# A change to a kernel

A Trainium2 kernel in Tile for eight cores. Each change is traced through the code before it is run; then its result is given, and at the end why.

## The inputs

From the reference program:

~~~python
kernel_name = 'mk_sandwich_d1_jaxref_r8_5f4898'
~~~

The reference program's inputs, by name, type and shape, before any split over the cores:

~~~text
L0_attn_hidden_states: bfloat16 [8, 256, 256]
L0_attn_in_proj_w: bfloat16 [10304, 256]
L0_attn_conv_w: bfloat16 [6144, 4]
L0_attn_conv_b: bfloat16 [6144]
L0_attn_dt_bias: bfloat16 [64]
L0_attn_A_log: bfloat16 [64]
L0_attn_D: bfloat16 [64]
L0_attn_norm_w: bfloat16 [4096]
L0_attn_out_proj_w: bfloat16 [256, 4096]
L0_ffn_gate_w: bfloat16 [8, 256]
L0_ffn_expert_fc1: bfloat16 [8, 176, 256]
L0_ffn_expert_fc2: bfloat16 [8, 176, 256]
L0_ffn_expert_proj: bfloat16 [8, 256, 176]
L0_ffn_shared_fc1: bfloat16 [704, 256]
L0_ffn_shared_fc2: bfloat16 [704, 256]
L0_ffn_shared_proj: bfloat16 [256, 704]
L0_ffn_shared_gate_w: bfloat16 [1, 256]
~~~

## The kernel

This version passes the check below.

~~~python
import concourse.bass as bass
import concourse.tile as tile
from concourse import mybir
from concourse.masks import make_identity
from concourse.kernels.custom_comms.mesh import (
    tile_mesh_allgather_device,
    tile_mesh_alltoall_device,
)
ACT = mybir.ActivationFunctionType
ALU = mybir.AluOpType
BF = mybir.dt.bfloat16
F32 = mybir.dt.float32
ALL = ("core_a", "core_b", "hbm")
GROUPS = [list(range(8))]
EPS = 1e-5
NB, L, HID = 8, 256, 256
H_LOC, P_HD = 8, 64
CH = H_LOC * P_HD
NPH = 4
BPP = NB // NPH
F_E, F_S = 176, 88
NCH = 17
def input_shard_spec():
    return {
        "L0_attn_dt_bias": (ALL,),
        "L0_attn_A_log": (ALL,),
        "L0_attn_D": (ALL,),
        "L0_attn_norm_w": (ALL,),
        "L0_attn_out_proj_w": (None, ALL),
        "L0_ffn_expert_fc1": (ALL, None, None),
        "L0_ffn_expert_fc2": (ALL, None, None),
        "L0_ffn_expert_proj": (None, ALL, None),
        "L0_ffn_shared_fc1": (ALL, None),
        "L0_ffn_shared_fc2": (ALL, None),
        "L0_ffn_shared_proj": (ALL, None),
    }
def bc(ap, axis, n):
    a = ap.unsqueeze(axis)
    shape = list(a.shape)
    shape[axis] = n
    return a.to_broadcast(shape)
class Kernel:
    def __init__(self, tc, ins, outs):
        self.tc, self.nc = tc, tc.nc
        self.i = {k.replace("L0_attn_", "").replace("L0_ffn_", ""): v for k, v in ins.items()}
        self.out = outs[0]
    def loads(self):
        nc, i, c = self.nc, self.i, self.cp
        pid = nc.partition_id()
        x = i["hidden_states"]
        self.xin = [c.tile([128, 4, HID], BF, name=f"xin{p}") for p in range(NPH)]
        def load_x(p, eng):
            eng.dma_start(
                out=self.xin[p][:],
                in_=x[BPP * p : BPP * (p + 1)].rearrange("b (j p) c -> p (b j) c", p=128),
            )
        w, cw, cb = i["in_proj_w"], i["conv_w"], i["conv_b"]
        self.wnat = c.tile([128, 10, HID], BF, name="wnat")
        self.wdt_nat = c.tile([8, HID], BF, name="wdt_nat")
        self.cw = c.tile([128, 6, 4], BF, name="cw")
        self.small = c.tile([128, 3, 8], BF, name="small_in")
        load_x(0, nc.sync)
        load_x(1, nc.sync)
        nc.scalar.dma_start(
            out=self.wnat[:, 8:10, :],
            in_=w[8192:10240, :].rearrange("(n r) c -> r n c", n=2)[bass.ds(pid * 128, 128)],
        )
        nc.sync.dma_start(
            out=self.wnat[:, 0:4, :],
            in_=w[bass.ds(4096 + pid * 512, 512), :].rearrange("(a p) c -> p a c", p=128),
        )
        nc.scalar.dma_start(
            out=self.cw[:, 4:6, :],
            in_=cw[4096:6144, :].rearrange("(n r) k -> r n k", n=2)[bass.ds(pid * 128, 128)],
        )
        nc.scalar.dma_start(
            out=self.cw[:, 0:4, :],
            in_=cw[bass.ds(pid * 512, 512), :].rearrange("(a p) k -> p a k", p=128),
        )
        nc.sync.dma_start(out=self.wdt_nat[:], in_=w[bass.ds(10240 + pid * 8, 8), :])
        for n, key in enumerate(("dt_bias", "A_log", "D")):
            nc.scalar.dma_start(out=self.small[:, n, :], in_=i[key][:].partition_broadcast(128))
        nc.sync.dma_start(out=self.brow[0:1, 0:CH], in_=cb[bass.ds(pid * 512, 512)].unsqueeze(0))
        nc.sync.dma_start(
            out=self.brow[0:1, CH : CH + 256].rearrange("o (n r) -> o n r", n=2),
            in_=cb[4096:6144].rearrange("(n r) -> n r", n=2)[:, bass.ds(pid * 128, 128)].unsqueeze(0),
        )
        nc.sync.dma_start(
            out=self.wnat[:, 4:8, :],
            in_=w[bass.ds(pid * 512, 512), :].rearrange("(a p) c -> p a c", p=128),
        )
        for p in range(2, NPH):
            load_x(p, nc.sync)
        self.wo_nat = c.tile([128, 2, CH], BF, name="wo_nat")
        nc.sync.dma_start(
            out=self.wo_nat[:], in_=i["out_proj_w"].rearrange("(a p) c -> p a c", p=128)
        )
        self.nw_in = c.tile([128, 4], BF, name="nw_in")
        nc.sync.dma_start(out=self.nw_in[:], in_=i["norm_w"][:].rearrange("(a p) -> p a", p=128))
        self.fcn = c.tile([88, 2, 3, HID], BF, name="fcn")
        for w_, (e, s) in enumerate((("expert_fc1", "shared_fc1"), ("expert_fc2", "shared_fc2"))):
            nc.sync.dma_start(
                out=self.fcn[:, w_, 0:2, :], in_=i[e][0].rearrange("(a p) c -> p a c", p=88)
            )
            nc.sync.dma_start(out=self.fcn[:, w_, 2, :], in_=i[s][:, :])
        self.prn = self.work.tile([32, 2112], BF, name="f_hh", bufs=2)
        nc.sync.dma_start(
            out=self.prn[:, 0:1408].rearrange("p (e f) -> p e f", e=8),
            in_=i["expert_proj"].rearrange("e c f -> c e f"),
        )
        nc.sync.dma_start(out=self.prn[:, 1408:2112], in_=i["shared_proj"][:, :])
        self.gnat = c.tile([9, HID], BF, name="gnat")
        nc.sync.dma_start(out=self.gnat[0:8, :], in_=i["gate_w"][:, :])
        nc.sync.dma_start(out=self.gnat[8:9, :], in_=i["shared_gate_w"][:, :])
        self.xres = c.tile([64, NPH, HID], BF, name="xres")
        xr = x.rearrange("(p n) l c -> n l p c", n=2)
        for n in range(2):
            nc.sync.dma_start(
                out=self.xres[32 * n : 32 * n + 32], in_=xr[n][bass.ds(pid * 32, 32)],
            )
    def consts(self):
        nc, c = self.nc, self.cp
        self.mhalf = c.tile([128, 4], F32, name="mhalf")
        nc.vector.memset(self.mhalf[:], -0.5)
        self.ident = c.tile([128, 128], BF, name="ident")
        make_identity(nc, self.ident[:])
        self.RL = c.tile([128, 8, 3, 4, 32], BF, name="RL")
        nc.gpsimd.memset(self.RL[:], 0.0)
        nc.gpsimd.memset(self.RL[:, :, 0, :, 6:9], 1.0)
        nc.gpsimd.memset(self.RL[:, :, 1, :, 0:3], 1.0)
        nc.gpsimd.memset(self.RL[:, :, 2, :, 3:6], 1.0)
        self.hnT = c.tile([128, 2, NB, L], BF, name="hnT")
        self.brow = c.tile([128, CH + 256], BF, name="brow")
        nc.vector.memset(self.brow[:], 0.0)
        self.orow = c.tile([128, 512], BF, name="orow")
        nc.vector.memset(self.orow[:], 0.0)
        nc.vector.memset(self.orow[0:1, :], 1.0)
        self.xraw = c.tile([128, 4, BPP, 3 + L], BF, name="xraw")
        nc.vector.memset(self.xraw[:, :, :, 0:3], 0.0)
        self.bcraw = c.tile([128, 2, BPP, 3 + L], BF, name="bcraw")
        nc.vector.memset(self.bcraw[:, :, :, 0:3], 0.0)
        lnw = c.tile([128, 1], F32, name="lnw")
        nc.scalar.activation(out=lnw[:], in_=self.mhalf[:, 0:1], func=ACT.Exp)
    def consts2(self):
        nc, c = self.nc, self.cp
        self.tri = c.tile([128, 128], F32, name="tri")
        nc.gpsimd.memset(self.tri[:], 1.0)
        nc.gpsimd.affine_select(
            out=self.tri[:], in_=self.tri[:], compare_op=ALU.is_ge, fill=0.0,
            base=0, pattern=[[1, 128]], channel_multiplier=-1,
        )
        self.ones32 = c.tile([128, 128], F32, name="ones32")
        nc.gpsimd.memset(self.ones32[:], 1.0)
        self.negr = c.tile([128, 4, 128], BF, name="negr")
        nc.gpsimd.memset(self.negr[0:32], 0.0)
        nc.gpsimd.affine_select(
            out=self.negr[0:32], in_=self.negr[0:32], compare_op=ALU.is_ge, fill=-1e30,
            base=0, pattern=[[32, 4], [-1, 128]], channel_multiplier=1,
        )
        for q in range(1, 4):
            nc.vector.tensor_copy(out=self.negr[32 * q : 32 * q + 32], in_=self.negr[0:32])
        self.onesb = c.tile([128, 32], BF, name="onesb")
        nc.gpsimd.memset(self.onesb[:], 1.0)
        self.meancol = c.tile([128, 1], BF, name="meancol")
        nc.gpsimd.memset(self.meancol[:], 1.0 / (32 * 4096))
    def consts3(self):
        nc, c = self.nc, self.cp
        self.sel = c.tile([9, 2112], BF, name="sel")
        nc.gpsimd.memset(self.sel[:], 1.0)
        e = self.sel[:, 0:1408]
        nc.gpsimd.affine_select(
            out=e, in_=e, compare_op=ALU.is_ge, fill=0.0, base=0,
            pattern=[[1, 1408]], channel_multiplier=-F_E,
        )
        nc.gpsimd.affine_select(
            out=e, in_=e, compare_op=ALU.is_gt, fill=0.0, base=F_E,
            pattern=[[-1, 1408]], channel_multiplier=F_E,
        )
        s = self.sel[:, 1408:2112]
        nc.gpsimd.affine_select(
            out=s, in_=s, compare_op=ALU.is_ge, fill=0.0, base=-8,
            pattern=[[0, 704]], channel_multiplier=1,
        )
    def small_consts(self):
        nc, c = self.nc, self.cp
        self.negA = c.tile([128, 8], F32, name="negA")
        ea = c.tile([128, 8], F32, name="ea")
        nc.scalar.activation(out=ea[:], in_=self.small[:, 1, :], func=ACT.Exp)
        nc.vector.tensor_scalar_mul(out=self.negA[:], in0=ea[:], scalar1=-1.0)
        self.dtb = c.tile([128, 8], F32, name="dtb")
        nc.vector.tensor_copy(out=self.dtb[:], in_=self.small[:, 0, :])
    def small_consts2(self):
        nc, c = self.nc, self.cp
        dh = c.tile([128, 8], F32, name="dh")
        nc.vector.tensor_scalar_mul(out=dh[:], in0=self.small[:, 2, :], scalar1=0.5)
        self.DI = c.tile([128, 8, 128], BF, name="DI")
        nc.gpsimd.tensor_tensor(
            out=self.DI[:], in0=bc(self.ident[:], 1, 8), in1=bc(dh[:], 2, 128), op=ALU.mult
        )
        self.nw = c.tile([128, 4], F32, name="nw")
        nc.vector.tensor_scalar_mul(out=self.nw[:], in0=self.nw_in[:], scalar1=0.5)
    def wtrans(self, name, src, n, tag, eng):
        nc = self.nc
        t = self.cp.tile([128, 2, n * 128], BF, name=name)
        ps = self.ps.tile([128, 2, n * 128], BF, name="g", bufs=4)
        for k in range(2):
            for a in range(n):
                nc.tensor.transpose(
                    out=ps[:, k, a * 128 : (a + 1) * 128],
                    in_=self.wnat[:, src + a, k * 128 : (k + 1) * 128], identity=self.ident[:],
                )
        eng(out=t[:], in_=ps[:])
        return t
    def conv_taps(self):
        nc, c = self.nc, self.cp
        self.dg = c.tile([128, 6, 4, 128], BF, name="dg")
        for a in (4, 5, 0, 1, 2, 3):
            (nc.gpsimd if a < 4 else nc.vector).tensor_tensor(
                out=self.dg[:, a], in0=bc(self.ident[:], 1, 4), in1=bc(self.cw[:, a, :], 2, 128), op=ALU.mult
            )
    def dt_weights(self):
        nc, c = self.nc, self.cp
        self.wdt = c.tile([128, 2, 8], BF, name="wdt")
        ps = self.ps.tile([128, 2, 8], BF, name="g", bufs=4)
        for k in range(2):
            nc.tensor.transpose(
                out=ps[:, k, :], in_=self.wdt_nat[:, k * 128 : (k + 1) * 128], identity=self.ident[0:8, 0:8]
            )
        nc.vector.tensor_copy(out=self.wdt[:], in_=ps[:])
    def out_weights(self):
        nc, c = self.nc, self.cp
        self.wo = c.tile([128, 4, HID], BF, name="wo")
        ps = self.ps.tile([128, 4, HID], BF, name="g", bufs=4)
        for ct in range(4):
            for a in range(2):
                nc.tensor.transpose(
                    out=ps[:, ct, a * 128 : (a + 1) * 128],
                    in_=self.wo_nat[:, a, ct * 128 : (ct + 1) * 128], identity=self.ident[:],
                )
        for ct in range(4):
            nc.vector.tensor_scalar(
                out=self.wo[:, ct, :], in0=ps[:, ct, :], scalar1=self.nw[:, ct : ct + 1], scalar2=None,
                op0=ALU.mult,
            )
    def ffn_weights(self):
        tc, nc, c = self.tc, self.nc, self.cp
        mE = c.tile([128, 4, F_E], BF, name="mE")
        mS = c.tile([128, 4, F_S], BF, name="mS")
        for w in range(2):
            ps = self.ps.tile([128, 2, 3, 88], BF, name="g", bufs=4)
            for k in range(2):
                for a in range(3):
                    nc.tensor.transpose(
                        out=ps[:, k, a, :], in_=self.fcn[:, w, a, k * 128 : (k + 1) * 128],
                        identity=self.ident[0:88, 0:88],
                    )
            nc.vector.tensor_copy(
                out=mE[:, 2 * w : 2 * w + 2, :], in_=ps[:, :, 0:2, :].rearrange("p k a f -> p k (a f)")
            )
            nc.scalar.copy(out=mS[:, 2 * w : 2 * w + 2, :], in_=ps[:, :, 2, :])
        mP = c.tile([128, NCH, 32], BF, name="mP")
        ps = self.ps.tile([128, NCH, 32], BF, name="g", bufs=4)
        for a in range(NCH):
            n = min(128, 2112 - a * 128)
            nc.tensor.transpose(
                out=ps[0:n, a, :], in_=self.prn[:, a * 128 : a * 128 + n], identity=self.ident[0:32, 0:32]
            )
        nc.vector.memset(mP[:, NCH - 1, :], 0.0)
        nc.scalar.copy(out=mP[:, 0 : NCH - 1, :], in_=ps[:, 0 : NCH - 1, :])
        nc.vector.tensor_copy(out=mP[0:64, NCH - 1, :], in_=ps[0:64, NCH - 1, :])
        self.gT = c.tile([128, 2, 9], BF, name="gT")
        ps = self.ps.tile([128, 2, 10], BF, name="g", bufs=4)
        for k in range(2):
            nc.tensor.transpose(
                out=ps[:, k, 0:9], in_=self.gnat[:, k * 128 : (k + 1) * 128], identity=self.ident[0:9, 0:9]
            )
        nc.vector.tensor_copy(out=self.gT[:], in_=ps[:, :, 0:9])
        self.fE = c.tile([128, 4, 8, F_E], BF, name="fE")
        self.fS = c.tile([128, 4, 8, F_S], BF, name="fS")
        self.pr = c.tile([128, 8, NCH * 32], BF, name="pr")
        with tc.collective(
            replica_groups=GROUPS, shared_outs=[self.fE[:], self.fS[:], self.pr[:]], sems=1
        ) as cc:
            (recv,) = cc.sems
            n = 0
            for dst, src, pat in (
                (self.fE, mE[:], "R p w f -> S p w R f"),
                (self.fS, mS[:], "R p w f -> S p w R f"),
                (self.pr, mP[:].rearrange("p a c -> p (a c)"), "R p f -> S p R f"),
            ):
                cc.remote_dma_broadcast_einops(dst[:], src, remote_sem=recv, repeat=pat)
                n += 16
            cc.wait_inc(recv, n, acquire=[self.fE[:], self.fS[:], self.pr[:]])
    def rstd(self, out, var):
        nc = self.nc
        n = out.shape[1]
        t = self.work.tile([out.shape[0], n], F32, name=f"rstd{n}", bufs=4)
        nc.vector.tensor_scalar_add(out=t[:], in0=var, scalar1=EPS)
        nc.gpsimd.tensor_tensor(out=out, in0=t[:], in1=self.mhalf[0 : out.shape[0], 0:n], op=ALU.pow)
    def ln_in(self, p):
        nc, w = self.nc, self.work
        st = w.tile([128, 4, 6], F32, name="st", bufs=2)
        mv = w.tile([128, 4, 2], F32, name="mv", bufs=2)
        rs = w.tile([128, 4], F32, name="rs", bufs=2)
        hn = w.tile([128, 4, HID], BF, name="hn", bufs=2)
        xin = self.xin[p]
        for t in range(4):
            nc.vector.bn_stats(out=st[:, t, :], in_=xin[:, t, :])
        for t in range(4):
            nc.vector.bn_aggr(out=mv[:, t, :], in_=st[:, t, :])
        self.rstd(rs[:], mv[:, :, 1])
        yield
        for t in range(4):
            nc.vector.tensor_scalar(
                out=hn[:, t, :], in0=xin[:, t, :], scalar1=mv[:, t, 0:1], scalar2=rs[:, t : t + 1],
                op0=ALU.subtract, op1=ALU.mult,
            )
        yield
        ps = self.ps.tile([128, 2, 4, 128], BF, name="g", bufs=4)
        for k in range(2):
            for t in range(4):
                nc.tensor.transpose(
                    out=ps[:, k, t, :], in_=hn[:, t, k * 128 : (k + 1) * 128], identity=self.ident[:]
                )
        nc.vector.tensor_copy(
            out=self.hnT[:, :, BPP * p : BPP * (p + 1), :],
            in_=ps[:].rearrange("p k (b j) i -> p k b (j i)", b=BPP),
        )
        yield
    def silu2(self, out, ps):
        nc = self.nc
        th = self.work.tile(list(ps.shape), F32, name="th", bufs=3)
        nc.scalar.activation(out=th[:], in_=ps, func=ACT.Tanh, scale=0.5)
        nc.vector.scalar_tensor_tensor(out=out, in0=th[:], scalar=1.0, in1=ps, op0=ALU.add, op1=ALU.mult)
    def gtile(self, p, shape, early=False):
        if early and p == 0:
            return self.ps.tile(shape, F32, name="d", bufs=4)
        return self.ps.tile(shape, F32, name="g", bufs=4)
    def project(self, p, w, lo, early=False):
        ps = self.gtile(p, [128, BPP, L], early)
        for k in range(2):
            self.nc.tensor.matmul(
                out=ps[:], lhsT=w[:, k, lo : lo + 128], rhs=self.hnT[:, k, BPP * p : BPP * (p + 1), :],
                start=(k == 0), stop=(k == 1),
            )
        return ps
    def stage_bc(self, p):
        nc, w = self.nc, self.work
        bcT = self.P[p]["bcT"] = w.tile([128, 2, BPP, L], BF, name="bcT", bufs=2)
        raw = self.bcraw
        for n in range(2):
            ps = self.project(p, self.wbc, n * 128, True)
            nc.scalar.copy(out=raw[:, n, :, 3 : 3 + L], in_=ps[:])
            yield
        for n in range(2):
            ps = self.gtile(p, [128, BPP, L])
            nc.tensor.matmul(
                out=ps[:].rearrange("p b i -> p (b i)"), lhsT=self.brow[:, CH + n * 128 : CH + (n + 1) * 128],
                rhs=self.orow[:], start=True, stop=False,
            )
            for tap in range(4):
                nc.tensor.matmul(
                    out=ps[:], lhsT=self.dg[:, 4 + n, tap], rhs=raw[:, n, :, tap : tap + L], start=False, stop=(tap == 3)
                )
            self.silu2(bcT[:, n], ps[:])
            yield
    def stage_x(self, p):
        nc, w = self.nc, self.work
        xs = self.P[p]["xs"] = w.tile([128, 2, BPP, CH], BF, name="xs", bufs=2)
        raw = self.xraw
        for ct in range(4):
            ps = self.project(p, self.wx, ct * 128, True)
            (nc.vector.tensor_copy if ct % 2 else nc.scalar.copy)(out=raw[:, ct, :, 3 : 3 + L], in_=ps[:])
            yield
        for b in range(BPP):
            for jt in range(2):
                ps = self.gtile(p, [128, 4, 128])
                nc.tensor.matmul(
                    out=ps[:].rearrange("p a c -> p (a c)"), lhsT=self.orow[:, 0:128], rhs=self.brow[:, 0:CH], start=True, stop=False
                )
                for ct in range(4):
                    for tap in range(4):
                        nc.tensor.matmul(
                            out=ps[:, ct], lhsT=raw[:, ct, b, jt * 128 + tap : jt * 128 + tap + 128],
                            rhs=self.dg[:, ct, tap], start=False, stop=(ct == 3 and tap == 3),
                        )
                self.silu2(xs[:, jt, b, :], ps[:].rearrange("p a c -> p (a c)"))
                yield
    def stage_z(self, p):
        sz = self.P[p]["sz"] = self.work.tile([128, 4, BPP, L], BF, name="sz", bufs=2)
        for ct in range(4):
            ps = self.project(p, self.wz, ct * 128)
            self.silu2(sz[:, ct], ps[:])
            yield
    def dt_pair(self, u):
        nc, c, w = self.nc, self.cp, self.work
        nt = 4 * BPP
        ps = self.ps.tile([128, nt, 8], F32, name="g", bufs=4)
        for n in range(2):
            for jt in range(2):
                for b in range(BPP):
                    t = (n * 2 + jt) * BPP + b
                    for k in range(2):
                        nc.tensor.matmul(
                            out=ps[:, t, :],
                            lhsT=self.hnT[:, k, BPP * (2 * u + n) + b, jt * 128 : jt * 128 + 128],
                            rhs=self.wdt[:, k, :], start=(k == 0), stop=(k == 1),
                        )
        sh = [128, nt, 8]
        v = w.tile(sh, F32, name="dt_v", bufs=1)
        nc.vector.tensor_tensor(out=v[:], in0=ps[:], in1=bc(self.dtb[:], 1, nt), op=ALU.add)
        na = w.tile(sh, F32, name="dt_na", bufs=1)
        nc.vector.scalar_tensor_tensor(out=na[:], in0=v[:], scalar=-1.0, in1=v[:], op0=ALU.mult, op1=ALU.min)
        e = w.tile(sh, F32, name="dt_e", bufs=1)
        nc.scalar.activation(out=e[:], in_=na[:], func=ACT.Exp)
        l = w.tile(sh, F32, name="dt_l", bufs=1)
        nc.scalar.activation(out=l[:], in_=e[:], func=ACT.Ln, bias=1.0)
        dt = w.tile(sh, F32, name="dt", bufs=1)
        nc.vector.scalar_tensor_tensor(out=dt[:], in0=v[:], scalar=0.0, in1=l[:], op0=ALU.max, op1=ALU.add)
        dA = self.dA[u] = c.tile(sh, F32, name=f"dA{u}")
        nc.vector.tensor_tensor(out=dA[:], in0=dt[:], in1=bc(self.negA[:], 1, nt), op=ALU.mult)
        dth = self.dth[u] = c.tile(sh, F32, name=f"dth{u}")
        nc.vector.tensor_scalar_mul(out=dth[:], in0=dt[:], scalar1=0.5)
    def decay(self, p):
        nc, w, P = self.nc, self.work, self.P[p]
        RL = self.RL
        if p % 2 == 0:
            dA5 = self.dA[p // 2][:].rearrange("p (u j b) h -> p u j b h", u=2, j=2)
            cs = self.ps.tile([128, 2, 2, BPP, 8], F32, name="g", bufs=4)
            nc.tensor.matmul(out=cs[:, :, 0], lhsT=self.tri[:], rhs=dA5[:, :, 0], start=True, stop=True)
            nc.tensor.matmul(out=cs[:, :, 1], lhsT=self.tri[:], rhs=dA5[:, :, 1], start=True, stop=False)
            nc.tensor.matmul(out=cs[:, :, 1], lhsT=self.ones32[:], rhs=dA5[:, :, 0], start=False, stop=True)
            Rv = RL[:, :, 0, :, 0:6].rearrange("p t q (s n) -> p t q s n", s=2)
            def part(n):
                return Rv[:, :, :, :, n]
            csv = cs[:].rearrange("p u j b (q s) -> p (u j b) q s", s=2)
            r1 = w.tile([128, 8, 4, 2], F32, name="r1", bufs=1)
            r2 = w.tile([128, 8, 4, 2], F32, name="r2", bufs=1)
            nc.vector.tensor_copy(out=part(0), in_=csv)
            nc.vector.tensor_tensor(out=r1[:], in0=csv, in1=part(0), op=ALU.subtract)
            nc.vector.tensor_copy(out=part(1), in_=r1[:])
            nc.vector.tensor_tensor(out=r2[:], in0=r1[:], in1=part(1), op=ALU.subtract)
            nc.vector.tensor_copy(out=part(2), in_=r2[:])
            for s in range(2):
                nc.vector.tensor_scalar_mul(
                    out=RL[:, :, 1 + s, :, 6:9], in0=RL[:, :, 0, :, 3 * s : 3 * s + 3], scalar1=-1.0
                )
        yield
        RLT = P["RLT"] = w.tile([128, BPP, 3, 2, 128], BF, name="RLT", bufs=2)
        for b in range(BPP):
            pt = self.ps.tile([128, 3, 2, 128], BF, name="g", bufs=4)
            for kind in range(3):
                for jt in range(2):
                    nc.tensor.transpose(
                        out=pt[:, kind, jt, :],
                        in_=RL[:, (p % 2) * 4 + jt * BPP + b, kind].rearrange("p q c -> p (q c)"), identity=self.ident[:],
                    )
            nc.vector.tensor_copy(out=RLT[:, b], in_=pt[:])
            yield
    def mix(self, p):
        nc, w, P = self.nc, self.work, self.P[p]
        bcT = P["bcT"]
        CB = P["CB"] = w.tile([128, BPP, 3, 128], BF, name="cb", bufs=2)
        for b in range(BPP):
            ps = self.ps.tile([128, 3, 128], F32, name="g", bufs=4)
            nc.tensor.matmul(
                out=ps[:, 0:2, :], lhsT=bcT[:, 0, b, 0:128], rhs=bcT[:, 1, b, :], start=True, stop=True
            )
            nc.tensor.matmul(
                out=ps[:, 2, :], lhsT=bcT[:, 0, b, 128:256], rhs=bcT[:, 1, b, 128:256], start=True, stop=True
            )
            nc.scalar.mul(out=CB[:, b], in_=ps[:], mul=0.25)
            yield
        xdt = P["xdt"] = w.tile([128, 2, BPP, CH], BF, name="xdt", bufs=2)
        for b in range(BPP):
            for jt in range(2):
                nc.gpsimd.tensor_tensor(
                    out=xdt[:, jt, b, :].rearrange("p (h e) -> p h e", h=8),
                    in0=P["xs"][:, jt, b, :].rearrange("p (h e) -> p h e", h=8),
                    in1=bc(self.dth[p // 2][:, ((p % 2) * 2 + jt) * BPP + b, :], 2, P_HD), op=ALU.mult,
                )
            yield
    def stage_b(self, p):
        nc, w, P = self.nc, self.work, self.P[p]
        RLT, CB = P["RLT"], P["CB"]
        M1, M0 = [], {}
        d = [self.ps.tile([128, BPP, 2, 128], F32, name="d", bufs=4) for _ in range(4)]
        for b in range(BPP):
            for s in range(2):
                for q in range(4):
                    r = slice(32 * q, 32 * q + 9)
                    nc.tensor.matmul(
                        out=d[q][:, b, s, :], lhsT=RLT[r, b, 1 + s, 1, :], rhs=RLT[r, b, 0, 1, :],
                        start=(b == 0 and s == 0), stop=False,
                    )
        for i in range(4):
            for q in range(4):
                r = slice(32 * q, 32 * q + 32)
                nc.tensor.matmul(
                    out=d[q][:].rearrange("p b s i -> p (b s) i")[:, :, 32 * i : 32 * i + 32],
                    lhsT=self.negr[r, i, :], rhs=bc(self.ident[r, r], 1, 4), start=False, stop=(i == 3),
                )
        for q in range(4):
            e = w.tile([128, BPP, 2, 128], BF, name="E", bufs=4)
            nc.scalar.activation(out=e[:], in_=d[q][:], func=ACT.Exp)
            m = w.tile([128, BPP, 2, 128], BF, name="M1", bufs=4)
            nc.vector.tensor_tensor(out=m[:], in0=e[:], in1=bc(CB[:, :, 2, :], 2, 2), op=ALU.mult)
            M1.append(m)
        yield
        y2 = w.tile([128, 4, BPP, L], BF, name="y2", bufs=1)
        yg = w.tile([128, 4, BPP, L], BF, name="yg", bufs=1)
        def decays(b):
            M0[b] = []
            d = [self.ps.tile([128, 2, L], F32, name="d", bufs=4) for _ in range(4)]
            for s in range(2):
                for q in range(4):
                    r = slice(32 * q, 32 * q + 9)
                    nc.tensor.matmul(
                        out=d[q][:, s, :], lhsT=RLT[r, b, 1 + s, 0, :],
                        rhs=RLT[r, b, 0].rearrange("p j i -> p (j i)"), start=(s == 0), stop=False,
                    )
            for i in range(4):
                for q in range(4):
                    r = slice(32 * q, 32 * q + 32)
                    nc.tensor.matmul(
                        out=d[q][:, :, 32 * i : 32 * i + 32],
                        lhsT=self.negr[r, i, :], rhs=bc(self.ident[r, r], 1, 2), start=False, stop=(i == 3),
                    )
            for q in range(4):
                e = w.tile([128, 2, L], BF, name="E", bufs=4)
                nc.scalar.activation(out=e[:], in_=d[q][:], func=ACT.Exp)
                m = w.tile([128, 2, L], BF, name="M0", bufs=8)
                nc.vector.tensor_tensor(
                    out=m[:], in0=e[:], in1=bc(CB[:, b, 0:2, :].rearrange("p j i -> p (j i)"), 1, 2), op=ALU.mult
                )
                M0[b].append(m)
        def outputs(b, cp):
            xs, xdt, sz = P["xs"], P["xdt"], P["sz"]
            yp = self.ps.tile([128, 2, L], F32, name="g", bufs=4)
            for cc in range(2):
                ct = 2 * cp + cc
                for n in range(4):
                    for s in range(2):
                        h = 2 * ct + s
                        hc = slice(h * P_HD, (h + 1) * P_HD)
                        o = yp[64 * s : 64 * s + 64, cc, :]
                        if n == 0:
                            nc.tensor.matmul(out=o, lhsT=xdt[:, 0, b, hc], rhs=M0[b][ct][:, s, :], start=True, stop=False)
                        elif n == 1:
                            nc.tensor.matmul(out=o[:, 128:256], lhsT=xdt[:, 1, b, hc], rhs=M1[ct][:, b, s, :], start=False, stop=False)
                        else:
                            jt = n - 2
                            nc.tensor.matmul(
                                out=o[:, jt * 128 : jt * 128 + 128], lhsT=xs[:, jt, b, hc], rhs=self.DI[:, h, :],
                                start=False, stop=(jt == 1),
                            )
            nc.scalar.activation(out=y2[:, 2 * cp : 2 * cp + 2, b, :], in_=yp[:], func=ACT.Square)
            nc.vector.tensor_tensor(
                out=yg[:, 2 * cp : 2 * cp + 2, b, :], in0=yp[:], in1=sz[:, 2 * cp : 2 * cp + 2, b, :], op=ALU.mult
            )
        for b in range(BPP):
            decays(b)
            yield
        for b in range(BPP):
            for cp in range(2):
                outputs(b, cp)
                yield
        pay = w.tile([128, 8, 3, BPP, 32], BF, name="pay", bufs=1)
        for c in range(3):
            ps = self.ps.tile([128, BPP, L], F32, name="g", bufs=4)
            for ct in range(4):
                if c < 2:
                    nc.tensor.matmul(
                        out=ps[:], lhsT=self.wo[:, ct, c * 128 : (c + 1) * 128], rhs=yg[:, ct], start=(ct == 0), stop=(ct == 3)
                    )
                else:
                    nc.tensor.matmul(
                        out=ps[32 * ct : 32 * ct + 32], lhsT=self.onesb[:], rhs=y2[:, ct], start=True, stop=True
                    )
            dst = pay[:, :, c].rearrange("p r b t -> p b r t")
            src = ps[:].rearrange("p b (r t) -> p b r t", t=32)
            if c == 0:
                nc.vector.tensor_copy(out=dst, in_=src)
            else:
                nc.scalar.copy(out=dst, in_=src)
            yield
        rx = P["rx"] = self.work.tile([128, 8, 3 * BPP * 32], BF, name="rx", bufs=3)
        tile_mesh_alltoall_device(
            self.tc, rx[:], pay[:].rearrange("p r c b t -> p r (c b t)"), replica_groups=GROUPS
        )
    def ffn(self, phases):
        nc, w = self.nc, self.work
        T = 64 * len(phases)
        ps = self.ps.tile([T, HID + 1], F32, name="g", bufs=4)
        for n, p in enumerate(phases):
            v = self.P[p]["rx"][:].rearrange("p s (c t) -> p s c t", c=3)
            tp = slice(64 * n, 64 * n + 64)
            for c in range(3):
                for s in range(8):
                    o = ps[tp, c * 128 : (c + 1) * 128] if c < 2 else ps[tp, 256:257]
                    nc.tensor.matmul(
                        out=o, lhsT=v[:, s, c, :], rhs=self.ident[:] if c < 2 else self.meancol[:],
                        start=(s == 0), stop=(s == 7),
                    )
            if n + 1 < len(phases):
                yield
        st = w.tile([T, 6], F32, name="f_st", bufs=2)
        mv = w.tile([T, 2], F32, name="f_mv", bufs=2)
        ve = w.tile([T, 1], F32, name="f_ve", bufs=2)
        nc.vector.tensor_scalar(
            out=ve[:], in0=ps[:, 256:257], scalar1=EPS, scalar2=EPS, op0=ALU.add, op1=ALU.mult
        )
        nc.vector.bn_stats(out=st[:], in_=ps[:, 0:HID])
        nc.vector.bn_aggr(out=mv[:], in_=st[:])
        nc.vector.tensor_tensor(out=ve[:], in0=ve[:], in1=mv[:, 1:2], op=ALU.add)
        ra = w.tile([T, 1], F32, name="f_ra", bufs=2)
        nc.gpsimd.tensor_tensor(out=ra[:], in0=ve[:], in1=self.mhalf[0:T, 0:1], op=ALU.pow)
        x1 = w.tile([T, HID], F32, name="x1", bufs=2)
        nc.vector.tensor_scalar(
            out=x1[:], in0=ps[:, 0:HID], scalar1=mv[:, 0:1], scalar2=ra[:], op0=ALU.subtract, op1=ALU.mult
        )
        for n, p in enumerate(phases):
            tp = slice(64 * n, 64 * n + 64)
            nc.vector.tensor_tensor(out=x1[tp], in0=x1[tp], in1=self.xres[:, p], op=ALU.add)
        st2 = w.tile([T, 6], F32, name="f_st", bufs=2)
        mv2 = w.tile([T, 2], F32, name="f_mv", bufs=2)
        nc.vector.bn_stats(out=st2[:], in_=x1[:])
        nc.vector.bn_aggr(out=mv2[:], in_=st2[:])
        r2 = w.tile([T, 1], F32, name="f_r2", bufs=2)
        self.rstd(r2[:], mv2[:, 1:2])
        hn = w.tile([T, HID], BF, name="f_hn", bufs=2)
        nc.vector.tensor_scalar(
            out=hn[:], in0=x1[:], scalar1=mv2[:, 0:1], scalar2=r2[:], op0=ALU.subtract, op1=ALU.mult
        )
        yield
        pt = self.ps.tile([128, 2, T], BF, name="g", bufs=4)
        for k in range(2):
            nc.tensor.transpose(out=pt[:, k, :], in_=hn[:, k * 128 : (k + 1) * 128], identity=self.ident[0:T, 0:T])
        hT = w.tile([128, 2, T], BF, name="f_hT", bufs=2)
        nc.vector.tensor_copy(out=hT[:], in_=pt[:])
        yield
        pl = self.ps.tile([T, 9], F32, name="g", bufs=4)
        for k in range(2):
            nc.tensor.matmul(out=pl[:], lhsT=hT[:, k, :], rhs=self.gT[:, k, :], start=(k == 0), stop=(k == 1))
        lg = w.tile([T, 9], F32, name="f_lg", bufs=2)
        nc.vector.tensor_copy(out=lg[:], in_=pl[:])
        top = w.tile([T, 8], F32, name="f_top", bufs=2)
        nc.vector.max(out=top[:], in_=lg[:, 0:8])
        nmx = w.tile([T, 1], F32, name="f_nmx", bufs=2)
        nc.vector.tensor_scalar_mul(out=nmx[:], in0=top[:, 0:1], scalar1=-1.0)
        pe = w.tile([T, 9], F32, name="f_pe", bufs=2)
        sm = w.tile([T, 1], F32, name="f_sm", bufs=2)
        nc.scalar.activation(out=pe[:, 0:8], in_=lg[:, 0:8], func=ACT.Exp, bias=nmx[:], accum_out=sm[:])
        nc.scalar.activation(out=pe[:, 8:9], in_=lg[:, 8:9], func=ACT.Exp, scale=-1.0)
        rc = w.tile([T, 2], F32, name="f_rc", bufs=2)
        nc.vector.tensor_copy(out=rc[:, 0:1], in_=sm[:])
        nc.vector.tensor_scalar_add(out=rc[:, 1:2], in0=pe[:, 8:9], scalar1=1.0)
        nc.vector.reciprocal(out=rc[:], in_=rc[:])
        cm = w.tile([T, 9], BF, name="f_cm", bufs=2)
        keep = w.tile([T, 8], F32, name="f_keep", bufs=2)
        nc.vector.tensor_scalar(
            out=keep[:], in0=lg[:, 0:8], scalar1=top[:, 1:2], scalar2=rc[:, 0:1], op0=ALU.is_ge, op1=ALU.mult
        )
        nc.vector.tensor_tensor(out=cm[:, 0:8], in0=keep[:], in1=pe[:, 0:8], op=ALU.mult)
        nc.vector.tensor_copy(out=cm[:, 8:9], in_=rc[:, 1:2])
        yield
        hh = w.tile([128, NCH, T], BF, name="f_hh", bufs=2)
        cT = w.tile([9, T], BF, name="f_cT", bufs=2)
        G = 512 // T
        groups = [(g0, min(G, NCH - g0), min(128, 2112 - g0 * 128)) for g0 in range(0, NCH, G)]
        def fcw(wk, f0, n):
            if f0 < 1408:
                return self.fE[:, wk].rearrange("p r f -> p (r f)")[:, f0 : f0 + n]
            return self.fS[:, wk].rearrange("p r f -> p (r f)")[:, f0 - 1408 : f0 - 1408 + n]
        for m, (g0, ng, n) in enumerate(groups):
            pn = "g" if m < 2 and T == 128 else "d"
            p1 = self.ps.tile([128, G, T], F32, name=pn, bufs=4)
            p2 = self.ps.tile([128, G, T], F32, name=pn, bufs=4)
            for which, pp in ((0, p1), (1, p2)):
                for a in range(ng):
                    for k in range(2):
                        nc.tensor.matmul(
                            out=pp[0:n, a, :], lhsT=fcw(2 * which + k, (g0 + a) * 128, n), rhs=hT[:, k, :],
                            start=(k == 0), stop=(k == 1),
                        )
            th = w.tile([128, G, T], F32, name="th", bufs=3)
            u = w.tile([128, G, T], BF, name="f_u", bufs=2)
            o = (slice(0, n), slice(0, ng))
            nc.scalar.activation(out=th[o], in_=p1[o], func=ACT.Tanh, scale=0.5)
            nc.vector.scalar_tensor_tensor(
                out=u[o], in0=th[o], scalar=1.0, in1=p1[o], op0=ALU.add, op1=ALU.mult
            )
            nc.vector.tensor_tensor(out=hh[0:n, g0 : g0 + ng], in0=p2[o], in1=u[o], op=ALU.mult)
            yield
            if m == min(1, len(groups) - 1):
                pc = self.ps.tile([9, T], BF, name="g", bufs=4)
                nc.tensor.transpose(out=pc[:], in_=cm[:], identity=self.ident[0:T, 0:T])
                nc.vector.tensor_copy(out=cT[:], in_=pc[:])
        for g0, ng, n in groups:
            p3 = self.ps.tile([128, G, T], F32, name="g", bufs=4)
            for a in range(ng):
                nc.tensor.matmul(
                    out=p3[0:n, a, :], lhsT=self.sel[:, (g0 + a) * 128 : (g0 + a) * 128 + n], rhs=cT[:],
                    start=True, stop=True,
                )
            v = hh[0:n, g0 : g0 + ng]
            nc.vector.scalar_tensor_tensor(
                out=v, in0=p3[0:n, 0:ng], scalar=0.5, in1=v, op0=ALU.mult, op1=ALU.mult
            )
            yield
        po = self.ps.tile([T, HID], F32, name="g", bufs=4)
        prv = self.pr[:].rearrange("p r (a c) -> p r a c", a=NCH)
        for a in range(NCH):
            n = min(128, 2112 - a * 128)
            nc.tensor.matmul(
                out=po[:].rearrange("p (r c) -> p r c", r=8), lhsT=hh[0:n, a, :], rhs=prv[0:n, :, a, :],
                start=(a == 0), stop=(a == NCH - 1),
            )
        st3 = w.tile([T, 6], F32, name="f_st", bufs=2)
        mv3 = w.tile([T, 2], F32, name="f_mv", bufs=2)
        nc.vector.bn_stats(out=st3[:], in_=po[:])
        nc.vector.bn_aggr(out=mv3[:], in_=st3[:])
        r3 = w.tile([T, 1], F32, name="f_r3", bufs=2)
        self.rstd(r3[:], mv3[:, 1:2])
        y = w.tile([T, HID], F32, name="f_y", bufs=1)
        nc.vector.tensor_scalar(
            out=y[:], in0=po[:], scalar1=mv3[:, 0:1], scalar2=r3[:], op0=ALU.subtract, op1=ALU.mult
        )
        yo = w.tile([T, HID], BF, name="f_yo", bufs=2)
        nc.vector.tensor_tensor(out=yo[:], in0=y[:], in1=x1[:], op=ALU.add)
        ev = self.work.tile([T, 8, HID], BF, name="every", bufs=2)
        tile_mesh_allgather_device(self.tc, ev[:], yo[:], "R p f -> S p R f", replica_groups=GROUPS)
        for k in range(2 * len(phases)):
            nc.sync.dma_start(
                out=self.out[2 * phases[0] + k].rearrange("(r t) c -> t r c", t=32),
                in_=ev[k * 32 : (k + 1) * 32],
            )
    def run(self):
        tc = self.tc
        with tc.tile_pool(name="const", bufs=1) as self.cp, tc.tile_pool(name="work", bufs=2) as self.work, \
                tc.tile_pool(name="ps", bufs=1, space=bass.MemoryType.PSUM) as self.ps, \
                tc.manual_schedule(engines={mybir.EngineType.PE, mybir.EngineType.Pool}):
            self.P = [{} for _ in range(NPH)]
            nc = self.nc
            self.dA, self.dth = {}, {}
            none = iter(())
            et = mybir.EngineType
            PRE = {et.DVE, et.SP, et.Activation}
            with tc.manual_schedule(engines=PRE):
                self.consts()
                self.loads()
                L0, L1 = self.ln_in(0), self.ln_in(1)
                self.wbc = self.wtrans("wbc", 8, 2, "g", nc.scalar.copy)
                next(L0)
                next(L1)
                self.dt_weights()
                self.wx = self.wtrans("wx", 0, 4, "g", nc.scalar.copy)
                next(L0)
                next(L0)
                next(L1)
                next(L1)
                self.conv_taps()
                bc0, x0, z0 = self.stage_bc(0), self.stage_x(0), self.stage_z(0)
                next(bc0)
                next(bc0)
                self.small_consts()
                self.dt_pair(0)
                for _ in range(4):
                    next(x0)
                self.consts2()
                d0, m0 = self.decay(0), self.mix(0)
                next(bc0)
                next(d0)
                next(bc0)
                self.small_consts2()
                next(x0)
                next(d0)
                next(d0)
                next(m0)
                next(m0)
                self.wz = self.wtrans("wz", 4, 4, "g", nc.scalar.copy)
                next(x0)
                next(m0)
            self.out_weights()
            for p in range(NPH):
                B = self.stage_b(p)
                C = X = Z = D = M = F = G = S = T = none
                if p + 1 < NPH:
                    C, X, Z = self.stage_bc(p + 1), self.stage_x(p + 1), self.stage_z(p + 1)
                    D, M = self.decay(p + 1), self.mix(p + 1)
                plan = "B C C X X B X X C C B D X Z B X Z B D X Z B D X Z B M M B B B M M"
                if p == 0:
                    S, T = self.ln_in(2), self.ln_in(3)
                    plan = (
                        "B x x C C B z z S T B m z z B X X B X X S T B C C B S T X Z D X Z D D B X Z B X Z M M B M M"
                    )
                if p == 1:
                    self.consts3()
                    plan = "B W C C X X B X X C C B t B B D B D B D X Z X Z X Z X Z M M B B B M M"
                if p == 2:
                    fa, fb = self.ffn((0, 1)), self.ffn((2,))
                    F = fa
                    plan = "B C C X X B X X C C B F D X Z B F X Z B D X Z B F D X Z B M M B F B B M M"
                if p == 3:
                    F, G = fa, fb
                    plan = "B F B F B F F B G B F B F B F F B G B G B"
                gens = {"B": B, "C": C, "X": X, "Z": Z, "D": D, "M": M, "F": F, "G": G, "S": S, "T": T}
                gens.update({"x": x0, "z": z0, "m": m0})
                for step in plan.split():
                    if step == "W":
                        self.ffn_weights()
                    elif step == "t":
                        self.dt_pair(1)
                    else:
                        next(gens[step], None)
                for n in "CXZDMBST":
                    for _ in gens[n]:
                        pass
            H = self.ffn((3,))
            for step in "F F F G G G H G G G G H H H H H H H H".split():
                next({"F": F, "G": G, "H": H}[step], None)
            for g in (F, G, H):
                for _ in g:
                    pass
def kernel(tc: tile.TileContext, ins: dict, outs: list) -> None:
    Kernel(tc, ins, outs).run()
~~~

## The check

Each version is built for the chip and then run in the instruction-level simulator with its race detector on. The run must end, and the outputs must be finite and agree with the reference within bounds. A version can fail by a data race, a semaphore race, a deadlock, NaN or inf, wrong values, a read of memory that it has not written, or a refusal by the build. The simulator fills memory that was never written with NaN and refuses most reads of bytes that still belong to an earlier tile. Tile gives a tile its slot at its first write; tiles of one tag take their slots in the order in which the code first writes them, while other ready work may be reordered; a deadlock over slots is found when the kernel is built.

## Change 1, to the kernel above

~~~diff
--- before.py
+++ after.py
@@ -579,7 +579,7 @@
                     )
             dst = pay[:, :, c].rearrange("p r b t -> p b r t")
             src = ps[:].rearrange("p b (r t) -> p b r t", t=32)
-            if c == 0:
+            if c == 0 and p + 1 < NPH:
                 nc.vector.tensor_copy(out=dst, in_=src)
             else:
                 nc.scalar.copy(out=dst, in_=src)
@@ -703,10 +703,10 @@
                     out=p3[0:n, a, :], lhsT=self.sel[:, (g0 + a) * 128 : (g0 + a) * 128 + n], rhs=cT[:],
                     start=True, stop=True,
                 )
+            cb = w.tile([128, G, T], BF, name="f_u", bufs=2)
+            nc.scalar.mul(out=cb[0:n, 0:ng], in_=p3[0:n, 0:ng], mul=0.5)
             v = hh[0:n, g0 : g0 + ng]
-            nc.vector.scalar_tensor_tensor(
-                out=v, in0=p3[0:n, 0:ng], scalar=0.5, in1=v, op0=ALU.mult, op1=ALU.mult
-            )
+            nc.vector.tensor_tensor(out=v, in0=v, in1=cb[0:n, 0:ng], op=ALU.mult)
             yield
         po = self.ps.tile([T, HID], F32, name="g", bufs=4)
         prv = self.pr[:].rearrange("p r (a c) -> p r a c", a=NCH)
@@ -803,7 +803,7 @@
                     plan = "B C C X X B X X C C B F D X Z B F X Z B D X Z B F D X Z B M M B F B B M M"
                 if p == 3:
                     F, G = fa, fb
-                    plan = "B F B F B F F B G B F B F B F F B G B G B"
+                    plan = "B F B G F B F B B F B F B B B B G G"
                 gens = {"B": B, "C": C, "X": X, "Z": Z, "D": D, "M": M, "F": F, "G": G, "S": S, "T": T}
                 gens.update({"x": x0, "z": z0, "m": m0})
                 for step in plan.split():
@@ -817,7 +817,7 @@
                     for _ in gens[n]:
                         pass
             H = self.ffn((3,))
-            for step in "F F F G G G H G G G G H H H H H H H H".split():
+            for step in "F F F F F H F G G H G H G H G G H H H H H H".split():
                 next({"F": F, "G": G, "H": H}[step], None)
             for g in (F, G, H):
                 for _ in g:
~~~

### Trace

1. The diff, hunk by hunk.
   - Hunk 1: in `stage_b(3)` the copy of PSUM `ps` (tag "g") to `pay[:, :, 0]` moves from vector to scalar.
   - Hunk 2: in `ffn`, a new tile `cb` of tag "f_u" (bufs=2, bf16 [128,G,T]) is written by `nc.scalar.mul` from `p3`. A vector multiply into `hh` then reads it.
   - Hunk 3: the p == 3 plan has new F, G and B positions.
   - Hunk 4: the tail order of F, G and H changes, which affects every `ffn` tag.

2. Hunk 1. Does the new engine cover the bytes? `dst` and `src` are unchanged, and c = 1, 2 already go through `nc.scalar.copy` with the same shapes. ScalarE may read PSUM and write SBUF bf16. For p = 3, `3 + 1 < 4` is false, so all three copies are scalar. The all-to-all still follows all three writes. Closed.

3. Hunk 2. Is `cb` written before its read, and is it precise enough?
   - For T=128, G=4: groups start at 0, 4, 8, 12, 16, the last with ng=1, n=64. For T=64, G=8: 0, 8, 16, the last with ng=1, n=64. `cb[0:n, 0:ng]` is written and read with the same bounds.
   - `sel` is one-hot over `cT` in bf16, so `p3` holds bf16 values and halving them is exact; little changes in the rounding.
   - Each `u` and `cb` is consumed before the next yield, so two "f_u" slots turn over. VectorE takes two SBUF inputs, both starting at partition 0. Closed.

4. Yields, counted for hunks 3 and 4.
   - `ffn((0,1))`: one between phases, one after `hn`, one after `hT`, one after `cm`, five groups, five second groups. That is 14 yields, and step 15 runs `po` to the all-gather.
   - `ffn` with one phase: 3 + 3 + 3 = 9 yields, and step 10 ends it.
   - `stage_b`: 1 + 2 + 4 + 3 = 10 yields, and the all-to-all comes on the 11th.

5. p == 3. F has had 4 steps from the p == 2 plan. The new plan holds 5 F, so F stands at 9, the end of its first groups. It holds 3 G and 10 B; the drain over "CXZDMBST" then issues the all-to-all. G's first step reads `rx` of phase 2, issued by the p = 2 drain. The fourth `rx` tile (bufs=3) needs phase 0's slot, last read in F step 1. No trouble here.

6. The tail: `F F F F F H F G G H G H G H G G H H H H H H`. The first five F are steps 10 to 14. Then H runs step 1, and only after it comes F step 15. In the old plan F stood at 12, so `F F F` finished it before any H. Which tiles does H step 1 need while F is unfinished?

7. Tag "x1" has bufs=2. F wrote its `x1` in step 2 and reads it last in step 15: `nc.vector.tensor_tensor(out=yo[:], in0=y[:], in1=x1[:], op=ALU.add)`. G wrote its `x1` in G step 1, during p == 3, and keeps it to G step 10, which only the closing drain runs. Both slots are therefore taken. H's `x1`, first written in H step 1, must wait for F's `yo`.

8. Can F's `yo` run ahead of H's blocked write? VectorE is not manually scheduled here, so its ready work may be reordered. `yo` needs `y`, which needs `r3`, produced by `self.rstd(r3[:], mv3[:, 1:2])` with a `nc.gpsimd` pow. Pool is under `manual_schedule`, so it keeps code order. H step 1 has its own `self.rstd(r2[:], mv2[:, 1:2])`, placed earlier in code; its pow needs `mv2`, from `st2`, from H's `x1`. The cycle is: H `x1` waits for F `yo`; F `yo` waits for F's `r3` pow; that pow sits behind H's `r2` pow on Pool; H's `r2` pow waits for H `x1`.

9. A second cycle arises without Pool. Tag "f_st" is first written in code order: H `st`, H `st2`, then F `st3`. H `st2` is `bn_stats` of the blocked `x1`, so F's `st3` cannot take its slot before it, and `yo` depends on `st3`. Tag "f_mv" repeats this.

10. The other long-held tag, "f_hh": `prn`, F, G, H. H first writes it in H step 4, after F step 15 in code. It adds no cycle. The PE side is also open: H's `ps` and F's `po` occupy two "g" banks of four.

11. Weighing. Hunks 1 and 2 and the p == 3 plan hold up. The tail places H step 1 before F step 15 with both "x1" slots held, and two fixed orders (Pool's, and the tag order of "f_st") close the cycle on every schedule. The forecast is a deadlock over slots, found when the kernel is built.

Verdict before the run: it deadlocks (chance of passing: 3 in 100).

### Result

The version deadlocked.

~~~text
concourse.bass_interp.DeadlockException: Deadlock detected!
Tile x1_2594 (needed by I-2595, InstTensorScalarPtr from kernel.py::619) is waiting for a slot of tag 'x1' (without tag= or offset=, a tile's tag is its name) of pool 'work' (bufs=2); all of that tag's slots are held by x1_1861, x1_2254.
If the tiles on a line above must be live at the same time, raise bufs= for their tag or give some of them another tag.
Core 0, ins I-2596, InstTensorTensor from kernel.py::624 deadlocked waiting for instruction I-2595, InstTensorScalarPtr from kernel.py::619 to complete in instruction I-2596
Core 0, ins I-2599, InstBNStats from kernel.py::627 deadlocked waiting for instruction I-2596, InstTensorTensor from kernel.py::624 to complete in instruction I-2599
Core 0, ins I-2600, InstBNStatsAggregate from kernel.py::628 deadlocked waiting for instruction I-2599, InstBNStats from kernel.py::627 to complete in instruction I-2600
Core 0, ins I-2603, InstTensorScalarPtr from kernel.py::298 deadlocked waiting for instruction I-2600, InstBNStatsAggregate from kernel.py::628 to complete in instruction I-2603
Core 0, ins I-2604, InstTensorTensor from kernel.py::299 deadlocked waiting for instruction I-2603, InstTensorScalarPtr from kernel.py::298 to complete in instruction I-2604
Core 0, ins I-2606, InstTensorScalarPtr from kernel.py::632 deadlocked waiting for instruction I-2596, InstTensorTensor from kernel.py::624 to complete in instruction I-2606
Core 0, ins I-2606, InstTensorScalarPtr from kernel.py::632 deadlocked waiting for instruction I-2600, InstBNStatsAggregate from kernel.py::628 to complete in instruction I-2606
Core 0, ins I-2606, InstTensorScalarPtr from kernel.py::632 deadlocked waiting for instruction I-2604, InstTensorTensor from kernel.py::299 to complete in instruction I-2606
Core 0, ins I-2627, InstBNStats from kernel.py::721 deadlocked waiting for instruction I-2599, InstBNStats from kernel.py::627 to start in instruction I-2627
[cut]
~~~

## Trying a fix

Steps 7 to 9 found this: x1_2594, needed by I-2595, is H's, and x1_1861 and x1_2254 are F's and G's. I-2604 is step 8's pow; I-2627 is step 9's `st3`. The repair must put F's closing step before H's first.

~~~diff
--- before.py
+++ after.py
@@ -818,5 +818,5 @@
                         pass
             H = self.ffn((3,))
-            for step in "F F F F F H F G G H G H G H G G H H H H H H".split():
+            for step in "F F F F F F H G G H G H G H G G H H H H H H".split():
                 next({"F": F, "G": G, "H": H}[step], None)
             for g in (F, G, H):
~~~

F stands at 9, so six F steps reach 15 and `yo` frees its x1 before H writes one; the last f_hh read is also earlier. G and H then fill the two slots of x1, f_hT, f_cm and f_cT. H takes ten steps, G nine, so G's all-gather follows H's in the closing drain, in the same order on every core. That reversal is the remaining risk, with the untested rounding of `cb`; both look small. Chance of passing: 93 in 100.

The patched version passed the check.

The run confirms that closing F before H's first step clears the deadlock, and that the reversed G and H gathers pass the check; nothing was run on a chip. No run tested `cb` alone. The patch cures the fault and gives up only H's first step ahead of F's fifteenth. "The repair must put F's closing step before H's first" is too strong: the message itself offers raising `bufs=` for `x1`.

## Why change 1 failed

A tile that finds every slot of its tag held can wait only for a release that no fixed order places behind its own first write. The rule comes from Tile's slots, from the code order of first writes within one tag, and from `manual_schedule` on Pool.

Before the change the tail opened with `F F F` from F's step 12, so F ended before H began.

On a chip. The build stops while the instructions are being ordered, so no program exists and nothing reaches a chip.

The trace in hindsight. The forecast of a deadlock was right, and by the true cause. Step 7 decided it, and the message prints the edge that step 9 supplied. Steps 7 and 9 hold.

The recounts agree: 14 yields for `ffn((0,1))`, 9 for one phase and 10 for `stage_b`; F at 9 after the new p == 3 plan against 12 before. G's tenth step is left to the closing drain.

Step 8's Pool cycle follows from the code, but the printed part of the message stops short of its last edge. The patched version moves one F ahead of the first H, so both cycles go: F's `st3` and its `r3` pow then come before H's `st2` and `r2` pow in code.

To carry over. When interleaved generators are reordered, count for each tag how many instances are live between first write and last read at every step. Where that exceeds `bufs`, check whether a fixed order, such as another tag's first writes or a manually scheduled engine, keeps the release behind the blocked write.
